# A change to a kernel

A Trainium2 kernel in raw Bass. Each change is traced through the code before it is run; then its result is given, and at the end why.

## The inputs

From the reference program:

~~~python
kernel_name = 'mk_lm_tower_d1_tok_ids768_r4_c7bfab'
~~~

The reference program's inputs, by name, type and shape:

~~~text
x: int32 [32, 128]
mask_BS_i1_0: int32 [32, 128]
pos_BS: int32 [32, 128]
L0_tok_word_emb: float32 [30522, 192]
L0_tok_pos_emb: float32 [128, 192]
L0_tok_type_emb: float32 [2, 192]
L0_tok_gamma: float32 [192]
L0_tok_beta: float32 [192]
L0_attn_Wk: float32 [192, 192]
L0_attn_Wq: float32 [192, 192]
L0_attn_Wv: float32 [192, 192]
L0_ffn_router_w: float32 [8, 192]
L0_ffn_w1: float32 [8, 512, 192]
L0_ffn_w2: float32 [8, 192, 512]
~~~

## The kernel

This version passes the check below. Parts that the changes do not touch are left out, as marked.

~~~python
import concourse.bass as bass
from concourse import mybir
from contextlib import ExitStack
def tower_kernel(nc, ids, pt_rows, word_emb, pos_emb, type_emb, gamma, beta,
                 wq, wk, wv_t, router_t, w1_t, w2_t, out):
    fp32, fp16, bf16, i32, u32 = (mybir.dt.float32, mybir.dt.float16, mybir.dt.bfloat16,
                                  mybir.dt.int32, mybir.dt.uint32)
    ALU = mybir.AluOpType
    ACT = mybir.ActivationFunctionType
    AX = mybir.AxisListType.X
    P = 128
    D = word_emb.shape[1]
    D2 = D - P
    TILES = ids.shape[1]
# ... lines 15 to 18 left out
    TOP = 2
    CH = 4
    CHUNKS = TILES // CH
    PAIRS = TILES // 2
# ... lines 23 to 25 left out
    SLOTS = (TOP * TOKENS + E * (P - 1)) // P
# ... lines 27 to 29 left out
    TRASH = PADS * TOP * P
    LEAD = 2
    ctx = ExitStack()
    with ctx:
# ... lines 34 to 38 left out
        y_rows = nc.dram_tensor("y_rows", (TOP * TOKENS + TRASH, D), fp32, kind="Internal").ap()
# ... lines 40 to 53 left out
        before = sb("before", [P, P], bf16)
        ones_b = sb("ones_b", [P, P], bf16)
        mean_w = sb("mean_w", [P, P])
        ones_f = sb("ones_f", [P, P])
        part = sb("part", [P, 2])
        part_i = sb("part_i", [P, 2], i32)
# ... lines 60 to 64 left out
        ids_sb = sb("ids_sb", [P, TILES], i32)
# ... lines 66 to 69 left out
        pt_ids = [sb(f"pt_ids{n}", [P, 2, CH * P], i32) for n in range(2)]
# ... lines 71 to 104 left out
        x2 = sb("x2", [P, CH, D])
        rows = [sb(f"rows{n}", [P, CH, ROW], fp16) for n in range(4)]
        x2T = sb("x2T", [P, CH, 3, P], fp16)
        rt_f = sb("rt_f", [P, 2, E])
        rt = sb("rt", [P, 4, E], fp16)
# ... lines 110 to 115 left out
        idxf = sb("idxf", [P, CH, TOP])
        picked = sb("picked", [P, TOP, TILES, E])
        top_p = sb("top_p", [P, TOP, TILES])
        marks = sb("marks", [P, CH + 1, E], bf16)
        place = sb("place", [P, CH, E])
        place_k = sb("place_k", [P, TOP, CH, E])
        slot_f = sb("slot_f", [P, TOP, CH])
        slot = [sb(f"slot{n}", [P, TOP, CH], i32) for n in range(2)]
# ... lines 124 to 126 left out
        sqs = sb("sqs", [P, 7])
        scale_i = sb("scale_i", [P, 4, 2], i32)
        scale = sb("scale", [P, 8])
        cnt = sb("cnt", [P, E])
        cnt_i = sb("cnt_i", [P, E], i32)
# ... lines 132 to 136 left out
        e_i = sb("e_i", [P, SLOTS], i32)
        row_i = sb("row_i", [P, SLOTS], i32)
        base_i = sb("base_i", [P, E], i32)
# ... lines 140 to 144 left out
        y_sb = [carve((D,)) for n in range(4)]
        y_to = [sb(f"y_to{n}", [P, 1], i32) for n in range(4)]
        imp = sb("imp", [P, E])
        bal = sb("bal", [P, TOP, TILES, E])
        wgt = sb("wgt", [P, TOP, TILES])
        wsum = sb("wsum", [P, TILES])
        junk = [bal[:].rearrange("p k t e -> p (k t e)").bitcast(bf16)[:, n * I:(n + 1) * I] for n in range(2)]
        word_f = word[:].rearrange("p t d -> p (t d)")
        n_pads = PADS * ROW // 2
        pads = word_f[:, 0:n_pads].rearrange("p (n r) -> p n r", n=PADS)
        passed = word_f[:, n_pads:n_pads + SLOTS * E].rearrange("p (t e) -> p t e", e=E)
        BACK = 2
# ... lines 157 to 168 stand in the diff
        s_w1in, s_w2in, s_rin = sem("w1_in"), sem("w2_in"), sem("router_in")
        s_word = [sem(f"words_in{n}") for n in range(2)]
        s_pt = [sem(f"pt_ids_in{n}") for n in range(2)]
        s_const = sem("const_ready")
        s_vc, s_ac, s_gc = sem("vector_step"), sem("squares_done"), sem("gpsimd_step")
        s_ac2 = sem("scalar_step")
        s_alone = sem("waits_alone")
        s_tab = sem("tables_ready")
        s_wqk, s_wqk_sb = sem("wqk_done"), sem("wqk_ready")
        s_oh, s_emb, s_embadd = sem("onehot_ready"), sem("emb_done"), sem("emb_added")
        s_wv, s_hv, s_coef = sem("word_variances_ready"), sem("h_variances_ready"), sem("coefs_ready")
        s_wg, s_hg, s_bg = sem("word_guesses_ready"), sem("h_guesses_ready"), sem("batch_guesses_ready")
        s_rowvar, s_bv = sem("rowvar_ready"), sem("batch_var_done")
        s_r2v, s_r2 = sem("second_variances_ready"), sem("second_guesses_ready")
        s_r2c, s_x2 = sem("second_coefs_ready"), sem("x2_ready")
# ... lines 184 to 189 left out
        s_lgx, s_ex, s_mk, s_rk = sem("logits_shifted"), sem("exp_ready"), sem("marks_ready"), sem("ranks_done")
        s_slot = sem("slots_ready")
        s_scat = [sem(f"scattered{n}") for n in range(4)]
        s_sq, s_sqs, s_scale = sem("squares_ready"), sem("squares_summed"), sem("scale_ready")
        s_whi, s_wlo = sem("w_high_ready"), sem("w_low_ready")
# ... lines 195 to 204 left out
        class Steps:
            def __init__(self, eng, s):
                self.eng, self.s, self.n = eng, s, 0
            def did(self, ins):
                self.n += 1
                ins.then_inc(self.s, 1)
                return self.n
            def wait(self, link=None):
                self.eng.wait_ge(self.s, self.n if link is None else link)
        def alone(eng):
            eng.sem_inc(s_alone, 1)
        def need(eng, s, n):
            if n > 0:
                eng.wait_ge(s, n)
        def mm(out_, lhsT, rhs, start, stop):
            return nc.tensor.matmul(out_, lhsT, rhs, start=start, stop=stop)
# ... lines 221 to 230 left out
        def _(sp):
# ... lines 232 to 236 left out
            def chunk_ids(k):
                need(sp, s_oh, k - 1)
# ... lines 239 to 246 left out
            sp.dma_start(rt_f[:, 0, :], router_t[0:P, :]).then_inc(s_rin, 16)
            sp.dma_start(rt_f[0:D2, 1, :], router_t[P:D, :]).then_inc(s_rin, 16)
            sp.dma_start(rt_f[D2:P, 1, :], router_t[P:D, :]).then_inc(s_rin, 16)
# ... lines 250 to 253 left out
            for k in range(2, CHUNKS):
                chunk_ids(k)
            sp.wait_ge(s_wlo, 2)
# ... lines 257 to 267 left out
            for n in range(4):
                sp.wait_ge(s_scat[n], 16 * TOP * CH * (CHUNKS // 4))
# ... lines 270 to 278 left out
            y_v = y_rows[0:TOP * TOKENS, :].rearrange("(b p k) d -> p b (k d)", p=P, k=TOP)
            for g in range(TILES // BACK):
                need(sp, s_fin, g - backs + 1)
# ... lines 282 to 286 left out
        def _(pool):
# ... lines 288 to 297 left out
            links.did(gp.memset(ones_f[:], 1.0))
# ... lines 299 to 309 left out
            for dst, pat, mult in ((iota_e[:], [[1, E]], 0), (token2[:], [[2 * P, TILES]], 2),
                                   (base[:], [[REGION, E]], 0), (tile_no[:], [[1, SLOTS]], 0)):
                links.did(gp.iota(dst, pat, base=0, channel_multiplier=mult,
                                  allow_small_or_imprecise_dtypes=True))
            links.wait()
            gp.nop().then_inc(s_const, 1)
            pool.wait_ge(s_ids, 16)
            def words(c):
                need(pool, s_word[c % 2], 16 * CH * (c // 2))
                for t in range(c * CH, (c + 1) * CH):
                    gp.indirect_dma_start(word[:, t, :], None, word_emb,
                                          bass.IndirectOffsetOnAxis(ids_sb[:, t:t + 1], 0))\
                      .then_inc(s_word[c % 2], 16)
            words(0)
            words(1)
            for c in range(2, CHUNKS):
# ... lines 326 to 332 stand in the diff
                    links.did(gp.iota(pads[:, :, D + 1], [[TOP * P, PADS]], base=TOP * TOKENS, channel_multiplier=TOP,
                                      allow_small_or_imprecise_dtypes=True))
                    links.wait()
                    gp.nop().then_inc(s_pads, 1)
                pool.wait_ge(s_slot, r + 1)
                for k in range(TOP):
                    for t in range(CH):
                        gp.indirect_dma_start(sorted_rows, bass.IndirectOffsetOnAxis(slot[r % 2][:, k, t:t + 1], 0),
                                              rows[n][:, t, :], None).then_inc(s_scat[n], 16)
            with pool.Fori(0, SLOTS // 4) as i:
                for q in range(4):
# ... lines 344 to 348 left out
        def _(pe):
# ... lines 350 to 352 left out
            def multiply_wq_wk():
                pe.wait_ge(s_attw, 6 * 16)
                for m, (lo, n) in enumerate(((0, P), (P, D2))):
                    mm(g[0:n, m * D:(m + 1) * D], wq_sb[:, 0, lo:lo + n], wk_sb[:, 0, :], True, False)
                    last = mm(g[0:n, m * D:(m + 1) * D], wq_sb[0:D2, 1, lo:lo + n], wk_sb[0:D2, 1, :], False, True)
                last.then_inc(s_wqk, 1)
            def embed(k, q):
                if q == 0:
                    pe.wait_ge(s_oh, k + 1)
                need(pe, s_embadd, 2 * k + q)
                for u in range(2):
                    dst = emb[:, u * D:(u + 1) * D]
                    t = slice((2 * q + u) * P, (2 * q + u + 1) * P)
                    for n in range(3):
                        mm(dst, onehot[:, 0, t], tab_p[n][:, 0, :], n == 0, False)
                    last = mm(dst, onehot[:, 1, t], type_p[:], False, True)
# ... lines 369 to 375 stand in the diff
                pe.wait_ge(s_xn, j + 1)
                need(pe, s_xtsb, j)
                for u in range(2):
                    nc.tensor.transpose(xt[:, u * P:(u + 1) * P], xn[par][:, u, 0:P], ident[:])
                    last = nc.tensor.transpose(xt[0:D2, (2 + u) * P:(3 + u) * P], xn[par][:, u, P:D], ident[:])
                last.then_inc(s_xt, 1)
            def project(j):
                par = j % 2
                if j == 0:
                    pe.wait_ge(s_wqk_sb, 1)
                pe.wait_ge(s_xtsb, j + 1)
                need(pe, s_gsb, j)
                for m, (lo, n) in enumerate(((0, P), (P, D2))):
                    dst = g[0:n, m * 2 * P:(m + 1) * 2 * P]
                    mm(dst, wqk[:, 0, lo:lo + n], xnT[par][:, 0, :], True, False)
                    last = mm(dst, wqk[0:D2, 1, lo:lo + n], xnT[par][0:D2, 1, :], False, True)
                last.then_inc(s_g, 1)
                need(pe, s_vsb, j)
                for u in range(2):
                    dst = v[:, u * D:(u + 1) * D]
                    mm(dst, xnT[par][:, 0, u * P:(u + 1) * P], wv_sb[:, 0, :], True, False)
                    last = mm(dst, xnT[par][0:D2, 1, u * P:(u + 1) * P], wv_sb[0:D2, 1, :], False, True)
                last.then_inc(s_v, 1)
            def scores(j):
                par = j % 2
                pe.wait_ge(s_gsb, j + 1)
                need(pe, s_ptsb, j)
                for u in range(2):
                    dst, c = s[:, u * P:(u + 1) * P], slice(u * P, (u + 1) * P)
                    mm(dst, gT[par][:, 0, c], xnT[par][:, 0, c], True, False)
                    last = mm(dst, gT[par][0:D2, 1, c], xnT[par][0:D2, 1, c], False, True)
# ... lines 407 to 412 left out
            def attend(j):
                par = j % 2
                need(pe, s_res, j)
                if j == 0:
                    pe.wait_ge(s_sqs, 2)
                    mm(o[:, 2 * D:2 * D + 1], ones_f[:], sqs[:, 1:2], True, True)
                pe.wait_ge(s_ptsb, j + 1)
                pe.wait_ge(s_vsb, j + 1)
                for u in range(2):
                    last = mm(o[:, u * D:(u + 1) * D], prT[par][:, u, :], v_sb[par][:, u, :], True, True)
                last.then_inc(s_o, 1)
            x2t = x2t_b[:].bitcast(fp16)
            def transpose_rows(r, q):
                pe.wait_ge(s_rows, r + 1)
                need(pe, s_x2tsb, 2 * r + q)
                for u in range(2):
                    for k in range(3):
                        at = (3 * u + k) * P
                        last = nc.tensor.transpose(x2t[:, at:at + P],
                                                   rows[r % 4][:, 2 * q + u, k * P:(k + 1) * P], ident16[:])
                last.then_inc(s_x2t, 1)
            def logits(r):
                need(pe, s_slot, r)
                need(pe, s_bg, min(r + 5, CHUNKS))
                for t in range(CH):
                    pe.wait_ge(s_x2tsb, 2 * r + t // 2 + 1)
                    for k, (a, b) in enumerate(((0, 0), (1, 0), (0, 1), (2, 2), (2, 3))):
                        last = mm(small[:, t * E:(t + 1) * E], x2T[:, t, a, :], rt[:, b, :], k == 0, k == 4)
# ... lines 441 to 459 stand in the diff
                    mm(o[:, 2 * D:2 * D + 1], ones_f[:], sqs[:, 2:3], True, True).then_inc(s_sq, 1)
                if pair(j):
                    scores(j)
# ... lines 463 to 468 stand in the diff
                        project(j + 1)
                    if chunk(c - 2):
                        transpose_rows(c - 2, 0)
                    if pair(j):
                        transpose_p(j)
                    if chunk(c - 2):
                        transpose_rows(c - 2, 1)
                    if pair(j + 2):
                        transpose_xn(j + 2)
# ... lines 478 to 489 stand in the diff
                        transpose_p(j)
                    if pair(j + 2):
                        transpose_xn(j + 2)
            pe.wait_ge(s_slot, CHUNKS)
            mm(bank[7][:, 0:TILES * E], ones_f[:], probs[:].rearrange("p t e -> p (t e)"), True, True)\
                .then_inc(s_imp, 1)
            xt_b = bank[0][:].bitcast(fp16)
            h_b, ht_b, y_b = [bank[1], bank[2]], [bank[3], bank[4]], [bank[5], bank[6]]
            for x in (s_xft,):
                pe.sem_inc(x, 4)
            for x in (s_h1, s_ht, s_y):
# ... lines 501 to 507 left out
            def experts(t, q, r):
# ... lines 509 to 523 left out
                if not fixed or 1 <= t <= SLOTS:
# ... lines 525 to 527 left out
                    for k, (a, b) in enumerate(((0, 0), (1, 0), (0, 1), (2, 2), (2, 3))):
                        last = mm(h_b[(q - 1) % 2][:], xT[(q - 1) % 2][:, a, :],
# ... lines 530 to 537 left out
                if not fixed or 3 <= t:
                    e = loaded[0][4 + q - 3]
                    par = (q - 3) % 2
                    if fixed and t == 3:
                        pe.wait_ge(s_wlo, 3)
                    pe.wait_ge(s_lo, t - 3 + 1 + LEAD)
                    pe.wait_ge(s_ysb, t - 5 + 1 + LEAD)
                    for c in range(IC):
                        at = e * (IC * 2 * D) + c * 2 * D
                        mm(y_b[par][:, 0:2 * D], hT[par][:, 0, c, :], w2_f[:, bass.ds(at, 2 * D)], c == 0, False)
                        last = mm(y_b[par][:, 0:D], hT[par][:, 1, c, :], w2_f[:, bass.ds(at, D)], False, c == IC - 1)
                    last.then_inc(s_y, 1)
            pe.wait_ge(s_plan, 1)
            pe.wait_ge(s_wlo, 2)
# ... lines 552 to 554 left out
        def _(dve):
# ... lines 556 to 558 left out
            def newton(n, link, var, eps_value, done):
                y, t = root_0[:, n, :], root_t[:, n, :]
                if link == 0:
                    return did(ve.scalar_tensor_tensor(out=t, in0=y, scalar=-0.5, in1=y, op0=ALU.mult, op1=ALU.mult))
                wait(done)
                if link == 1:
                    return did(ve.scalar_tensor_tensor(out=t, in0=var, scalar=eps_value, in1=t, op0=ALU.add, op1=ALU.mult))
                return did(ve.scalar_tensor_tensor(out=root[:, n, :], in0=t, scalar=1.5, in1=y, op0=ALU.add, op1=ALU.mult))
# ... lines 567 to 569 left out
            did(ve.tensor_tensor(tab_r[:], tab[:], tab_p[0][:], ALU.subtract)); wait()
            did(ve.tensor_copy(tab_p[1][:], tab_r[:])); wait()
            did(ve.tensor_tensor(tab_r[:], tab_r[:], tab_p[1][:], ALU.subtract)); wait()
# ... lines 573 to 578 left out
            ve.nop().then_inc(s_tab, 1)
            dve.wait_ge(s_gb, 32)
            u0, sh = scale_i, 23
            sc = scale[:].bitcast(i32)
            def exponent(dst, src, mul, add):
                did(ve.tensor_scalar(dst, src, mul, add, ALU.mult, ALU.add)); wait()
                did(ve.tensor_scalar(dst, dst, sh, None, ALU.arith_shift_left)); wait()
            def exponent_of(n):
                u = u0[:, n, 0:1]
                did(ve.tensor_copy(sqs[:, 3 + n:4 + n], bank[4][:, 2 * D:2 * D + 1])); wait()
                did(ve.tensor_scalar(u, sqs[:, 3 + n:4 + n].bitcast(i32), 24, None, ALU.logical_shift_right)); wait()
                return u
            def low(dst, src, hi, by):
                return ve.scalar_tensor_tensor(out=dst, in0=src, scalar=by, in1=hi, op0=ALU.mult, op1=ALU.subtract)
            def sum_squares(n, squares, cols):
                dve.wait_ge(s_ac, squares)
                ve.reduce_sum(sqs[:, n:n + 1], sq[:, n, 0:cols], axis=AX).then_inc(s_sqs, 1)
            def w1_scales():
                u = exponent_of(1)
                exponent(sc[:, 0:1], u, -1.0, 202.0)
                exponent(sc[:, 1:2], u, 1.0, 52.0)
                exponent(sc[:, 4:5], u, -1.0, 198.0)
                exponent(sc[:, 5:6], u, 1.0, 56.0)
                ve.nop().then_inc(s_scale, 1)
            def w2_scales():
                u = exponent_of(2)
                exponent(sc[:, 2:3], u, -1.0, 202.0)
                exponent(sc[:, 3:4], u, 1.0, 52.0)
                did(ve.tensor_tensor(scale[:, 6:7], scale[:, 3:4], scale[:, 5:6], ALU.mult)); wait()
                ve.nop().then_inc(s_scale, 1)
            def keep_wqk():
# ... lines 610 to 612 left out
                ve.nop().then_inc(s_wqk_sb, 1)
            w2_s = stage[:].rearrange("p e a i -> p (e a i)")[:, 0:E * IC * D].rearrange("p (e c d) -> p e c d", e=E, c=IC)
            def weights(j, part):
                if j == 0 and part == 0:
                    sum_squares(1, 17, 16)
                if W1_HIGH < j <= W1_HIGH + 8 and part % 2 == 0:
                    if part == 0:
                        dve.wait_ge(s_whi, j - W1_HIGH)
                    n = 2 * (j - W1_HIGH - 1) + part // 2
                    e, k = n // 2, n % 2
                    done = did(low(w1[:, e, 2 * k + 1, :], stage[:, e, k, :], w1[:, e, 2 * k, :], scale[:, 0:1]))
                    if n == 15:
                        wait(done)
                        ve.nop().then_inc(s_wlo, 1)
                if j == W2_SUM - 1 and part == 3:
                    sum_squares(2, 33, 16)
# ... lines 629 to 646 stand in the diff
                did(ve.tensor_scalar(onehot[:, 0, :], pt_ids[k % 2][:, 0, :], part[:, 0:1], None, ALU.is_equal))
                ve.tensor_scalar(onehot[:, 1, :], pt_ids[k % 2][:, 1, :], part[:, 1:2], None, ALU.is_equal)\
                    .then_inc(s_oh, 1)
            def add_words(k, q):
                t = CH * k + 2 * q
                dve.wait_ge(s_word[k % 2], 16 * CH * (k // 2 + 1))
                dve.wait_ge(s_emb, 2 * k + q + 1)
                ve.tensor_tensor(word[:, t:t + 2, :], word[:, t:t + 2, :],
                                 bank[5][:, 0:2 * D].rearrange("p (u d) -> p u d", u=2), ALU.add).then_inc(s_embadd, 1)
                return 2 * k + q + 1
            def word_stats(k, q, added):
                dve.wait_ge(s_embadd, added)
# ... lines 659 to 661 left out
            def aggregate(mv, st, done, ready):
                wait(done)
# ... lines 664 to 666 left out
                ve.nop().then_inc(ready, 1)
            def gamma_root(k, link, done=None):
                if link == 0:
                    dve.wait_ge(s_wg, k + 1)
                return newton(0, link, mv_w[:, :, 1], 1e-12, done)
            def gamma_part(k, u):
                for t in (2 * u, 2 * u + 1):
                    last = did(ve.scalar_tensor_tensor(out=word[:, CH * k + t, :], in0=word[:, CH * k + t, :],
                                                       scalar=mv_w[:, t, 0:1], in1=gb[:, 0, :],
                                                       op0=ALU.subtract, op1=ALU.mult))
                return last
            def beta_part(k, u, done):
                wait(done)
                for t in (2 * u, 2 * u + 1):
                    last = did(ve.scalar_tensor_tensor(out=h[:, CH * k + t, :], in0=word[:, CH * k + t, :],
                                                       scalar=root[:, 0, t:t + 1], in1=gb[:, 1, :],
                                                       op0=ALU.mult, op1=ALU.add))
                return last
            def h_stats(k, u, done):
                wait(done)
# ... lines 687 to 689 left out
            def row_variance(k, link, done=None):
                if link == 0:
                    dve.wait_ge(s_hv, k + 1)
                    return did(ve.tensor_scalar(var_eps[:], mv_h[:, :, 1], 1e-5, None, ALU.add))
                wait(done)
                if link == 1:
                    return did(ve.reciprocal(root_t[:, 1, :], var_eps[:]))
                ve.tensor_tensor(rowvar[:], root_t[:, 1, :], mv_h[:, :, 1], ALU.mult).then_inc(s_rowvar, 1)
            def coefs(k, link, done=None):
                tiles = slice(CH * k, CH * (k + 1))
                y, t, both = root[:, 1, :], root_t[:, 1, :], root_t[:, 2, :]
                if link == 0:
                    dve.wait_ge(s_hg, k + 1)
                    dve.wait_ge(s_bg, k + 1)
                    did(ve.scalar_tensor_tensor(out=both, in0=batch_var[:], scalar=1e-5, in1=var_eps[:],
                                                op0=ALU.add, op1=ALU.mult))
                    return did(ve.tensor_tensor(y, root_0[:, 1, :], root_0[:, 2, :], ALU.mult))
                wait(done)
                if link == 1:
                    return did(ve.scalar_tensor_tensor(out=t, in0=y, scalar=-0.5, in1=y, op0=ALU.mult, op1=ALU.mult))
                if link == 2:
                    return did(ve.tensor_tensor(t, t, both, ALU.mult))
                if link == 3:
                    return did(ve.scalar_tensor_tensor(out=coef1[:, tiles], in0=t, scalar=1.5, in1=y,
                                                       op0=ALU.add, op1=ALU.mult))
                ve.scalar_tensor_tensor(out=shift1[:, tiles], in0=mv_h[:, :, 0], scalar=-1.0, in1=coef1[:, tiles],
                                        op0=ALU.mult, op1=ALU.mult).then_inc(s_coef, 1)
            def row_max(j):
                dve.wait_ge(s_s, j + 1)
                need(dve, s_p, j - 1)
# ... lines 720 to 724 left out
            def residual(j, done):
# ... lines 726 to 729 left out
                wait(done)
                for u in range(2):
                    last = did(ve.scalar_tensor_tensor(out=h[:, 2 * j + u, :], in0=bank[4][:, u * D:(u + 1) * D],
                                                       scalar=rinv[par][:, u:u + 1], in1=h[:, 2 * j + u, :],
                                                       op0=ALU.mult, op1=ALU.add))
                return last
            def residual_stats(j, done):
                wait(done)
                ve.nop().then_inc(s_res, 1)
# ... lines 739 to 741 left out
            def residual_aggr(j, done):
                wait(done)
                for u in range(2):
                    last = did(ve.bn_aggr(mv2[:, 2 * j + u, :], st2[j % 2][:, u, :]))
                return last
            def residual_end(j, done):
                if j % 2:
                    wait(done)
                    ve.nop().then_inc(s_r2v, 1)
            def second_coefs(r, link, done=None):
                m = mv2[:, CH * r:CH * (r + 1), :]
                if link == 0:
                    dve.wait_ge(s_r2, r + 1)
                if link < 3:
                    return newton(3, link, m[:, :, 1], 1e-5, done)
                wait(done)
# ... lines 758 to 774 stand in the diff
                if link == 0:
                    dve.wait_ge(s_lg, r + 1)
                    return did(ve.tensor_reduce(lmax[:], lgp, axis=AX, op=ALU.max))
                wait(done)
                ve.tensor_tensor(lg[:], lgp, lmax[:].unsqueeze(2).to_broadcast([P, CH, E]), ALU.subtract)\
                    .then_inc(s_lgx, 1)
            def choose(r, link, done=None):
                tiles = slice(CH * r, CH * (r + 1))
                if link == 0:
                    dve.wait_ge(s_ex, r + 1)
                    return did(ve.reduce_sum(esum[:], lg[:], axis=AX))
                wait(done)
                if link == 1:
                    return did(ve.reciprocal(lmax[:], esum[:]))
                if link == 2:
                    return did(ve.tensor_tensor(probs[:, tiles, :], lg[:], lmax[:].unsqueeze(2).to_broadcast([P, CH, E]),
                                                ALU.mult))
                if link == 3:
                    for t in range(CH):
                        last = did(ve.max(top8[:, t, :], probs[:, CH * r + t, :]))
                    return last
                if link == 4:
                    for t in range(CH):
                        last = did(ve.max_index(idx8[:, t, :], top8[:, t, :], probs[:, CH * r + t, :]))
                    return last
                if link == 5:
                    return did(ve.tensor_copy(idxf[:], idx8[:, :, 0:TOP]))
                if link == 6:
                    for k in range(TOP):
                        did(ve.tensor_tensor(picked[:, k, tiles, :], iota_e[:].unsqueeze(1).to_broadcast([P, CH, E]),
                                             idxf[:, :, k:k + 1].to_broadcast([P, CH, E]), ALU.is_equal))
                    meta = rows[r % 4][:].bitcast(fp32)
                    did(ve.tensor_copy(meta[:, :, D], idxf[:, :, 0]))
                    did(ve.tensor_copy(meta[:, :, D + 1], token2[:, tiles]))
                    return did(ve.tensor_copy(top_p[:, :, tiles].rearrange("p k t -> p t k"), top8[:, :, 0:TOP]))
                ve.tensor_tensor(marks[:, 0:CH, :], picked[:, 0, tiles, :], picked[:, 1, tiles, :], ALU.add)\
                    .then_inc(s_mk, 1)
            def find_places(r, link, done=None):
                tiles = slice(CH * r, CH * (r + 1))
                rk = bank[7][:, AT_RANKS:AT_RANKS + (CH + 1) * E].rearrange("p (t e) -> p t e", e=E)
                if link == 0:
                    dve.wait_ge(s_rk, r + 1)
                    return did(ve.tensor_tensor(place[:], rk[:, 0:CH, :], base[:].unsqueeze(1).to_broadcast([P, CH, E]),
                                                ALU.add))
                wait(done)
                if link == 1:
                    for k in range(TOP):
                        did(ve.tensor_tensor(place_k[:, k, :, :], place[:], picked[:, k, tiles, :], ALU.mult))
                    return did(ve.tensor_tensor(base[:], base[:], rk[:, CH, :], ALU.add))
                if link == 2:
                    return did(ve.reduce_sum(slot_f[:], place_k[:], axis=AX))
# ... lines 826 to 855 stand in the diff
                weights(j, 1)
                if attn: residual_end(j - 1, at_r)
                if embed: word_stats(c + 4, 0, added)
                weights(j, 2)
                if pair(j + 1):
                    row_max(j + 1)
# ... lines 862 to 868 stand in the diff
                if norm: at_b1 = beta_part(c + 3, 1, at_b0)
                if second: at_2 = second_coefs(c - 1, 2, at_2)
                if attn: at_r = invert(j - 1)
                if norm: h_stats(c + 3, 0, at_b0)
                if second: second_coefs(c - 1, 3, at_2)
# ... lines 874 to 887 stand in the diff
                    need(dve, s_coef, c + 3)
                    aggregate(mv_h, st_h, at_h, s_hv)
                if attn: at_r = residual_aggr(j - 1, at_r)
                weights(j, 1)
                if embed: added = add_words(c + 4, 1)
                if attn: residual_end(j - 1, at_r)
                if router: at_l = shift_logits(c - 2, 0)
                if embed: at_e = word_stats(c + 4, 1, added)
                if router: shift_logits(c - 2, 1, at_l)
                if embed: aggregate(mv_w, st_w, at_e, s_wv)
                if chunk(c + 5):
                    one_hots(c + 5)
# ... lines 900 to 913 stand in the diff
                    odd_step(j, j // 2)
            wait()
            did(ve.tensor_copy(base_i[:], base[:])); wait()
            ve.nop().then_inc(s_base, 1)
            did(ve.tensor_scalar(cnt[:], iota_e[:], float(-REGION), float(P - 1), ALU.mult, ALU.add)); wait()
            did(ve.tensor_tensor(cnt_i[:], base[:], cnt[:], ALU.add)); wait()
            did(ve.tensor_scalar(cnt_i[:], cnt_i[:], 7, None, ALU.logical_shift_right)); wait()
            did(ve.tensor_copy(tiles_e[:], cnt_i[:])); wait()
            did(ve.tensor_tensor(upto[:], upto[:], tiles_e[:].unsqueeze(1).to_broadcast([P, E, E]), ALU.mult))
            did(ve.tensor_scalar(jump[:], tiles_e[:], float(-P), float(REGION), ALU.mult, ALU.add)); wait()
            did(ve.reduce_sum(last_e[:], upto[:], axis=AX)); wait()
# ... lines 925 to 928 left out
            did(ve.tensor_tensor(passed, passed, jump[:].unsqueeze(1).to_broadcast([P, SLOTS, E]), ALU.mult)); wait()
            did(ve.tensor_copy(e_i[:], e_f[:]))
            did(ve.reduce_sum(row_f[:], passed, axis=AX)); wait()
            did(ve.scalar_tensor_tensor(out=row_i[:], in0=tile_no[:], scalar=float(P), in1=row_f[:],
                                        op0=ALU.mult, op1=ALU.add)); wait()
            ve.nop().then_inc(s_plan, 1)
            for e in range(E):
                dve.wait_ge(s_whi, 8 + e + 1)
                done = did(low(w2[:, e, :, 1, :], w2_s[:, e], w2[:, e, :, 0, :], scale[:, 2:3]))
            wait(done)
            ve.nop().then_inc(s_wlo, 1)
# ... lines 940 to 942 left out
            did(ve.tensor_scalar(imp[:], imp[:], -1.0, 1.0 - 0.9, ALU.add, ALU.mult)); wait()
            did(ve.tensor_scalar(imp[:], imp[:], 1.0, 0.01, ALU.add, ALU.add)); wait()
            for k in range(TOP):
                did(ve.tensor_tensor(bal[:, k], picked[:, k], imp[:].unsqueeze(1).to_broadcast([P, TILES, E]), ALU.mult))
# ... lines 947 to 949 left out
            did(ve.tensor_tensor(wgt[:], wgt[:], top_p[:], ALU.mult)); wait()
            did(ve.tensor_tensor(wsum[:], wgt[:, 0, :], wgt[:, 1, :], ALU.add)); wait()
            did(ve.reciprocal(wsum[:], wsum[:])); wait()
            did(ve.tensor_tensor(wgt[:], wgt[:], wsum[:].unsqueeze(1).to_broadcast([P, TOP, TILES]), ALU.mult)); wait()
# ... lines 954 to 956 left out
            def experts(t, q, r):
                fixed = isinstance(t, int)
                if not fixed or t >= 3:
# ... lines 960 to 962 left out
                    ve.scalar_tensor_tensor(out=y_sb[m][:], in0=bank[5 + m % 2][:, 0:D], scalar=scale[:, 6:7],
                                            in1=y_lo[m % 2][:], op0=ALU.mult, op1=ALU.add).then_inc(s_ysb, 1)
# ... lines 965 to 970 left out
                if not fixed or 1 <= t <= SLOTS:
                    par = (q - 1) % 2
                    dve.wait_ge(s_hi, t)
                    ve.scalar_tensor_tensor(out=hT[par][:, 1, :, :], in0=bank[3 + par][:].rearrange("p (c k) -> p c k", c=IC),
                                            scalar=scale[:, 4:5], in1=hT[par][:, 0, :, :],
                                            op0=ALU.mult, op1=ALU.subtract).then_inc(s_lo, 1)
            run_experts(dve, experts)
            for g in range(TILES // BACK):
                dve.wait_ge(s_back[g % backs], 16 * (g // backs + 1))
                done = [None] * BACK
                for k in range(TOP):
                    for u in range(BACK):
                        t = BACK * g + u
                        if k > 0:
                            wait(done[u])
                        done[u] = did(ve.scalar_tensor_tensor(out=h[:, t, :], in0=back[g % backs][:, u, k, :],
                                                              scalar=wgt[:, k, t:t + 1], in1=h[:, t, :],
                                                              op0=ALU.mult, op1=ALU.add))
                wait()
                ve.nop().then_inc(s_fin, 1)
        @block.scalar
        def _(act):
# ... lines 993 to 997 left out
            def guess(n, var, eps_col, done):
                links.did(ac.activation(root_ln[:, n, :], var, ACT.Ln, bias=eps[:, eps_col:eps_col + 1])); links.wait()
                ac.activation(root_0[:, n, :], root_ln[:, n, :], ACT.Exp, scale=-0.5).then_inc(done, 1)
# ... lines 1001 to 1006 left out
            def batch_guess(k):
                act.wait_ge(s_bv, k + 1)
                links.did(ac.copy(batch_var[:], bank[7][:, AT_BATCH:AT_BATCH + CH])); links.wait()
                guess(2, batch_var[:], 1, s_bg)
# ... lines 1011 to 1013 left out
            def normalise(j):
                act.wait_ge(s_coef, j // 2 + 1)
                need(act, s_xt, j - 1)
# ... lines 1017 to 1021 left out
            def keep_xnT(j):
                act.wait_ge(s_xt, j + 1)
                need(act, s_s, j - 1)
                need(act, s_v, j - 1)
                ac.copy(xnT[j % 2][:, 0, :], bank[0][:, 0:2 * P])
                ac.copy(xnT[j % 2][0:D2, 1, :], bank[0][0:D2, 2 * P:4 * P]).then_inc(s_xtsb, 1)
            def keep_g(j):
                act.wait_ge(s_g, j + 1)
                need(act, s_s, j - 1)
                ac.copy(gT[j % 2][:, 0, :], bank[1][:, 0:2 * P])
                ac.copy(gT[j % 2][0:D2, 1, :], bank[1][0:D2, 2 * P:4 * P]).then_inc(s_gsb, 1)
            def keep_v(j):
                act.wait_ge(s_v, j + 1)
                need(act, s_o, j - 1)
                ac.copy(v_sb[j % 2][:].rearrange("p u d -> p (u d)"), bank[2][:, 0:2 * D]).then_inc(s_vsb, 1)
            def softmax(j):
                par = j % 2
                act.wait_ge(s_max, j + 1)
                need(act, s_pt_, j - 1)
                need(act, s_res, j - 1)
# ... lines 1042 to 1045 left out
            def keep_pT(j):
                act.wait_ge(s_pt_, j + 1)
                need(act, s_o, j - 1)
                ac.copy(prT[j % 2][:].rearrange("p u k -> p (u k)"), bank[3][:, 2 * P:4 * P]).then_inc(s_ptsb, 1)
            def second_norm(r):
                act.wait_ge(s_r2c, r + 1)
                need(act, s_rows, r)
                for t in range(CH):
                    last = ac.activation(x2[:, t, :], h[:, CH * r + t, :], ACT.Identity, scale=root[:, 3, t:t + 1],
                                         bias=shift2[:, t:t + 1])
                last.then_inc(s_x2, 1)
            def keep_x2T(r, q):
                need(act, s_lg, r)
# ... lines 1059 to 1061 left out
            def exp_logits(r):
                act.wait_ge(s_lgx, r + 1)
                ac.activation(lg[:], lg[:], ACT.Exp, scale=scale[:, 7:8]).then_inc(s_ex, 1)
# ... lines 1065 to 1088 left out
                        square_w2(n)
            nc.scalar.preload_act_table_set("natural_log_exp_and_others")
            act.wait_ge(s_eps, 2)
            act.wait_ge(s_rin, 48)
            ac.activation(junk[0][:, 0:2 * E], rt_f[:].rearrange("p a e -> p (a e)"), ACT.Square,
                          accum_out=sq[:, 0, 0:1]).then_inc(s_ac, 1)
            for j in STEPS:
                c = j // 2
                if pair(j):
                    softmax(j)
                if j % 2 == 0:
                    if chunk(c + 3):
# ... lines 1101 to 1108 stand in the diff
                if pair(j + 2):
                    normalise(j + 2)
                if j % 2 == 0:
                    if chunk(c - 2):
                        keep_x2T(c - 2, 0)
                if pair(j):
                    keep_pT(j)
                if j % 2 == 0 and chunk(c - 2):
                    keep_x2T(c - 2, 1)
                if pair(j + 2):
# ... lines 1119 to 1124 stand in the diff
                    else:
                        second_norm(c - 1)
                weights(j)
            act.wait_ge(s_scale, 2)
            for e in range(E):
                ac.activation(w2[:, e, :, 0, :], w2_s[:, e], ACT.Copy, scale=scale[:, 2:3]).then_inc(s_whi, 1)
            nc.scalar.preload_act_table_set("silu_and_others")
            for x in (s_xftsb, s_hs):
                act.sem_inc(x, LEAD)
            def experts(t, q, r):
                fixed = isinstance(t, int)
                if not fixed or 1 <= t <= SLOTS:
# ... lines 1137 to 1170 left out
    E, I, D = L0_ffn_w1.shape
# ... lines 1172 to 1196 left out
~~~

## The check

Each version is built for the chip and then run in the instruction-level simulator with its race detector on. The run must end, and the outputs must be finite and agree with the reference within bounds. A version can fail by a data race, a semaphore race, a deadlock, NaN or inf, wrong values, a read of memory that it has not written, or a refusal by the build. The simulator fills memory that was never written with NaN and refuses most reads of bytes that still belong to an earlier tile.

## Change 1, to the kernel above

~~~diff
--- before.py
+++ after.py
@@ -157,12 +157,13 @@
         backs = TILES // (TOP * BACK)
         back = [word[:, TOP * BACK * n:TOP * BACK * (n + 1), :].rearrange("p (b k) d -> p b k d", k=TOP)
                 for n in range(backs)]
-        STEPS = range(-8, PAIRS + 6)
+        STEPS = range(-8, PAIRS + 5)
         def chunk(k):
             return 0 <= k < CHUNKS
         def pair(j):
             return 0 <= j < PAIRS
         W1_HIGH, W2_SQUARES, W2_SUM = 2, 12, 17
+        ROUTER_SUM = -2
         AT_RANKS, AT_BATCH = CH * E, (2 * CH + 1) * E
         bank = [ctx.enter_context(nc.psum_tensor(f"bank{n}", [P, 512], fp32)) for n in range(8)]
         s_ids, s_small, s_attw, s_gb = sem("ids_in"), sem("small_in"), sem("attn_w_in"), sem("gb_in")
@@ -326,7 +327,7 @@
                 words(c)
             for r in range(CHUNKS):
                 n = r % 4
-                if r == CHUNKS - 4:
+                if r == CHUNKS - 5:
                     pool.wait_ge(s_rowvar, CHUNKS)
                     links.did(gp.memset(pads, 0.0))
                     links.wait()
@@ -369,7 +370,7 @@
                 last.then_inc(s_emb, 1)
             def batch_mean(k):
                 pe.wait_ge(s_rowvar, k + 1)
-                need(pe, s_lgx, k - 5 + 1)
+                need(pe, s_slot, k - 5 + 1)
                 mm(small[:, AT_BATCH:AT_BATCH + CH], mean_w[:], rowvar[:], True, True).then_inc(s_bv, 1)
             def transpose_xn(j):
                 par = j % 2
@@ -441,19 +442,20 @@
                 last.then_inc(s_lg, 1)
             def ranks(r):
                 pe.wait_ge(s_mk, r + 1)
-                need(pe, s_bg, min(r + 6, CHUNKS))
+                need(pe, s_lgx, min(r + 2, CHUNKS))
                 at = AT_RANKS
                 mm(small[:, at:at + (CH + 1) * E], before[:], marks[:].rearrange("p t e -> p (t e)"), True, False)
                 for t in range(CH):
                     last = mm(small[:, at + (t + 1) * E:at + (CH + 1) * E], ones_b[:],
                               marks[:, t:t + 1, :].to_broadcast([P, CH - t, E]), False, t == CH - 1)
                 last.then_inc(s_rk, 1)
-            pe.wait_ge(s_sqs, 1)
-            mm(o[:, 2 * D:2 * D + 1], ones_f[:], sqs[:, 0:1], True, True).then_inc(s_sq, 1)
             for j in STEPS:
                 c = j // 2
                 if j == -3:
                     multiply_wq_wk()
+                if j == ROUTER_SUM:
+                    pe.wait_ge(s_sqs, 1)
+                    mm(o[:, 2 * D:2 * D + 1], ones_f[:], sqs[:, 0:1], True, True).then_inc(s_sq, 1)
                 if j == W2_SUM:
                     pe.wait_ge(s_sqs, 3)
                     need(pe, s_res, PAIRS)
@@ -463,6 +465,8 @@
                 if pair(j - 1):
                     attend(j - 1)
                 if j % 2 == 0:
+                    if chunk(c - 3):
+                        ranks(c - 3)
                     if chunk(c + 4):
                         embed(c + 4, 0)
                     if pair(j + 1):
@@ -478,12 +482,10 @@
                     if chunk(c + 2):
                         batch_mean(c + 2)
                 else:
-                    if chunk(c - 3):
-                        ranks(c - 3)
+                    if chunk(c + 4):
+                        embed(c + 4, 1)
                     if pair(j + 1):
                         project(j + 1)
-                    if chunk(c + 4):
-                        embed(c + 4, 1)
                     if chunk(c - 2):
                         logits(c - 2)
                     if pair(j):
@@ -629,18 +631,18 @@
                 if j == W2_SUM and part == 0:
                     dve.wait_ge(s_sq, 2)
                     w2_scales()
-            sum_squares(0, 1, 1)
-            dve.wait_ge(s_sq, 1)
-            u = exponent_of(0)
-            exponent(sqs[:, 6:7].bitcast(i32), u, -1.0, 202.0)
-            exponent(sc[:, 7:8], u, 1.0, 52.0)
-            for k in range(2):
-                did(ve.tensor_scalar(rt[:, 2 * k, :], rt_f[:, k, :], sqs[:, 6:7], None, ALU.mult))
-            wait()
-            for k in range(2):
-                did(low(rt[:, 2 * k + 1, :], rt_f[:, k, :], rt[:, 2 * k, :], sqs[:, 6:7]))
-            wait()
-            ve.nop().then_inc(s_wlo, 1)
+            def router_parts():
+                dve.wait_ge(s_sq, 1)
+                u = exponent_of(0)
+                exponent(sqs[:, 6:7].bitcast(i32), u, -1.0, 202.0)
+                exponent(sc[:, 7:8], u, 1.0, 52.0)
+                for k in range(2):
+                    did(ve.tensor_scalar(rt[:, 2 * k, :], rt_f[:, k, :], sqs[:, 6:7], None, ALU.mult))
+                wait()
+                for k in range(2):
+                    did(low(rt[:, 2 * k + 1, :], rt_f[:, k, :], rt[:, 2 * k, :], sqs[:, 6:7]))
+                wait()
+                ve.nop().then_inc(s_wlo, 1)
             def one_hots(k):
                 need(dve, s_emb, 2 * k)
                 dve.wait_ge(s_pt[k % 2], 16 * (k // 2 + 1))
@@ -758,17 +760,20 @@
                 ve.scalar_tensor_tensor(out=shift2[:], in0=m[:, :, 0], scalar=-1.0, in1=root[:, 3, :],
                                         op0=ALU.mult, op1=ALU.mult).then_inc(s_r2c, 1)
             segs = ((0, P, 0, P), (P, D, 2 * P, 2 * P + D2))
-            def row_parts(r):
+            def row_parts(r, link, done=None):
                 row = rows[r % 4]
-                dve.wait_ge(s_x2, r + 1)
-                need(dve, s_scat[r % 4], 16 * TOP * CH * (r // 4))
-                for a, b, lo, hi in segs:
-                    last = did(ve.tensor_copy(row[:, :, lo:hi], x2[:, :, a:b]))
-                wait(last)
-                for a, b, lo, hi in segs:
-                    last = did(ve.tensor_tensor(row[:, :, lo + b - a:hi + b - a], x2[:, :, a:b], row[:, :, lo:hi],
-                                                ALU.subtract))
-                wait(last)
+                if link == 0:
+                    dve.wait_ge(s_x2, r + 1)
+                    need(dve, s_scat[r % 4], 16 * TOP * CH * (r // 4))
+                    for a, b, lo, hi in segs:
+                        last = did(ve.tensor_copy(row[:, :, lo:hi], x2[:, :, a:b]))
+                    return last
+                wait(done)
+                if link == 1:
+                    for a, b, lo, hi in segs:
+                        last = did(ve.tensor_tensor(row[:, :, lo + b - a:hi + b - a], x2[:, :, a:b], row[:, :, lo:hi],
+                                                    ALU.subtract))
+                    return last
                 ve.nop().then_inc(s_rows, 1)
             def shift_logits(r, link, done=None):
                 lgp = bank[7][:, 0:CH * E].rearrange("p (t e) -> p t e", t=CH)
@@ -826,30 +831,26 @@
                 need(dve, s_scat[(r - 2) % 4], 16 * TOP * CH * ((r - 2) // 4 + 1))
                 ve.tensor_copy(slot[r % 2][:], slot_f[:]).then_inc(s_slot, 1)
             def even_step(j, c):
-                router, attn, batch, norm, embed = chunk(c - 3), pair(j - 1), chunk(c + 2), chunk(c + 3), chunk(c + 4)
+                places, attn, batch, norm, embed = chunk(c - 3), pair(j - 1), chunk(c + 2), chunk(c + 3), chunk(c + 4)
                 last_pair = j == PAIRS
                 if last_pair: at_r = residual_aggr(j - 1, residual_stats(j - 1, residual(j - 1, invert(j - 1))))
                 if last_pair: residual_end(j - 1, at_r)
                 attn = attn and not last_pair
-                if router: at_c = choose(c - 3, 0)
                 if batch: at_v = row_variance(c + 2, 0)
-                if router: at_c = choose(c - 3, 1, at_c)
+                if norm: at_g = gamma_root(c + 3, 0)
                 if batch: at_v = row_variance(c + 2, 1, at_v)
-                if router: at_c = choose(c - 3, 2, at_c)
+                if norm: at_g = gamma_root(c + 3, 1, at_g)
                 if batch: row_variance(c + 2, 2, at_v)
-                if norm: at_g = gamma_root(c + 3, 0)
-                if router: at_c = choose(c - 3, 3, at_c)
-                if norm: at_g = gamma_root(c + 3, 1, at_g)
-                if router: at_c = choose(c - 3, 4, at_c)
                 if norm: at_g = gamma_root(c + 3, 2, at_g)
-                if router: at_c = choose(c - 3, 5, at_c)
                 if attn: at_r = invert(j - 1)
                 weights(j, 0)
-                if router: at_c = choose(c - 3, 6, at_c)
+                if places: at_f = find_places(c - 3, 0)
                 if attn: at_r = residual(j - 1, at_r)
-                if router: choose(c - 3, 7, at_c)
+                if places: at_f = find_places(c - 3, 1, at_f)
                 if norm: gamma_part(c + 3, 0)
+                if places: at_f = find_places(c - 3, 2, at_f)
                 if attn: at_r = residual_stats(j - 1, at_r)
+                if places: find_places(c - 3, 3, at_f)
                 if norm: gamma_end[0] = gamma_part(c + 3, 1)
                 if attn: at_r = residual_aggr(j - 1, at_r)
                 if embed: added = add_words(c + 4, 0)
@@ -862,7 +863,7 @@
                 weights(j, 3)
             def odd_step(j, c):
                 second, attn, batch, norm, embed = chunk(c - 1), pair(j - 1), chunk(c + 2), chunk(c + 3), chunk(c + 4)
-                places, router = chunk(c - 3), chunk(c - 2)
+                router = chunk(c - 2)
                 if second: at_2 = second_coefs(c - 1, 0)
                 if norm: at_b0 = beta_part(c + 3, 0, gamma_end[0])
                 if second: at_2 = second_coefs(c - 1, 1, at_2)
@@ -874,14 +875,10 @@
                 if batch: at_k = coefs(c + 2, 0)
                 if norm: at_h = h_stats(c + 3, 1, at_b1)
                 if batch: at_k = coefs(c + 2, 1, at_k)
-                if places: at_f = find_places(c - 3, 0)
                 if batch: at_k = coefs(c + 2, 2, at_k)
-                if places: at_f = find_places(c - 3, 1, at_f)
                 if batch: at_k = coefs(c + 2, 3, at_k)
-                if places: at_f = find_places(c - 3, 2, at_f)
                 if batch: coefs(c + 2, 4, at_k)
                 if attn: at_r = residual(j - 1, at_r)
-                if places: find_places(c - 3, 3, at_f)
                 weights(j, 0)
                 if attn: at_r = residual_stats(j - 1, at_r)
                 if norm:
@@ -900,14 +897,28 @@
                 weights(j, 2)
                 if pair(j + 1):
                     row_max(j + 1)
-                if second:
-                    row_parts(c - 1)
+                if second: at_p = row_parts(c - 1, 0)
+                if router: at_c = choose(c - 2, 0)
+                if second: at_p = row_parts(c - 1, 1, at_p)
+                if router: at_c = choose(c - 2, 1, at_c)
+                if second: row_parts(c - 1, 2, at_p)
+                if router:
+                    at_c = choose(c - 2, 2, at_c)
+                    at_c = choose(c - 2, 3, at_c)
+                    at_c = choose(c - 2, 4, at_c)
+                    at_c = choose(c - 2, 5, at_c)
+                    at_c = choose(c - 2, 6, at_c)
+                    choose(c - 2, 7, at_c)
                 weights(j, 3)
             one_hots(0)
             gamma_end = [None]
             for j in STEPS:
-                if j == -3:
+                if j == ROUTER_SUM - 1:
+                    sum_squares(0, 1, 1)
+                if j == -2:
                     keep_wqk()
+                if j == ROUTER_SUM + 1:
+                    router_parts()
                 if j % 2 == 0:
                     even_step(j, j // 2)
                 else:
@@ -1101,8 +1112,6 @@
                         embedding_guess(c + 3)
                     if chunk(c + 2):
                         first_guess(c + 2)
-                    if chunk(c - 3):
-                        exp_logits(c - 3)
                 if pair(j + 1):
                     keep_g(j + 1)
                     keep_v(j + 1)
@@ -1119,6 +1128,8 @@
                     keep_xnT(j + 2)
                 if j % 2 == 0 and chunk(c + 2):
                     batch_guess(c + 2)
+                if j % 2 and chunk(c - 2):
+                    exp_logits(c - 2)
                 if chunk(c - 1):
                     if j % 2 == 0:
                         second_guess(c - 1)
~~~

### Trace

1. The hunks, in order.
 - `STEPS` ends at `PAIRS + 4` instead of `PAIRS + 5`; `ROUTER_SUM = -2` is new.
 - GpSimd: the pads block (`pads`, an alias of `word`) moves from `r == CHUNKS - 4` to `CHUNKS - 5`.
 - PE `batch_mean`: the wait on `s_lgx` becomes one on `s_slot` (bank 7).
 - PE `ranks`: the wait on `s_bg` becomes `need(pe, s_lgx, min(r + 2, CHUNKS))` (bank 7).
 - PE: the router square sum (bank 4, `s_sq`) moves from before the loop to step -2.
 - PE: `ranks(c - 3)` moves from odd steps to the even step before; `embed(c + 4, 1)` moves ahead of `project`.
 - DVE: the router scaling becomes `router_parts()`, called at step -1; `sum_squares(0, 1, 1)` goes to step -3; `keep_wqk` to step -2.
 - DVE: `row_parts` is split into links 0, 1, 2 (`rows`, `s_rows`).
 - DVE: `choose` moves from even (chunk c-3) to the odd step before (chunk c-2); `find_places` moves from odd to even.
 - ACT: `exp_logits` moves from even (c-3) to odd (c-2).

2. Sizes. `W2_SUM` is 17 and asks for `s_res` at `PAIRS`. `CHUNKS` is a multiple of 4, since `16 * TOP * CH * (CHUNKS // 4)` is awaited for each of four buffers. The value itself is in omitted lines. `PAIRS = 16`, `CHUNKS = 8` fits, and serves for numbers below; nothing rests on more than `CHUNKS >= 2`. New steps are then -8 to 20. The last `ranks(7)` and `find_places(7)` need c = 10, j = 20, which is included. The last `choose(7)` and `logits(7)` need c = 9, j = 19. The shorter range closes.

3. Pads. With 8 chunks the block runs at r = 3 and waits for `s_rowvar` at 8. `row_variance(7)` is at c = 5, j = 10. Does something before j = 10 need chunk 3's scatter? Its slots come only from `find_places(3)` at j = 12, so nothing earlier can. `row_parts(4)` at j = 11 needs chunk 0's scatter, which GpSimd issues before r = 3. Are the `word` bytes free? `beta_part(7)` at j = 9 is the last printed reader, and `h_stats` waits for it before the variance. This closes.

4. Router sum. DVE at j = -3 runs `sum_squares(0, 1, 1)`, giving `s_sqs = 1`; PE at j = -2 waits for 1 and multiplies into bank 4, raising `s_sq` to 1; DVE at j = -1 waits for that. DVE at j = -2 runs `keep_wqk`, served by PE's `multiply_wq_wk` at j = -3. Can bank 4 be overwritten while `exponent_of(0)` reads it? The next PE write is `attend(0)` at j = 1, which waits `s_sqs` at 2. That second increment comes from `weights(0, 0)` on DVE after `router_parts`, whose copy was waited for. `rt` and `scale[:, 7:8]` are finished at j = -1. `logits(0)` at j = 5 reaches PE through `s_rows`, incremented later on DVE after waits, so `rt` is written first. Closed.

5. `row_parts` and `choose` at odd j = 5 (c = 2). DVE order is `shift_logits(0, 0)`, `shift_logits(0, 1)`, later `row_parts(1, 0)`, `choose(0, 0)`. ACT order is `exp_logits(0)`, then `second_norm(1)`. `exp_logits(0)` waits `s_lgx >= 1`, already raised; `second_norm(1)` waits `s_r2c`, raised from `second_coefs(1, 3)` earlier on DVE in that step. So `row_parts(1, 0)`, waiting `s_x2 >= 2`, is served. `choose(0, 6)` writes metadata in `rows[0]`, while `row_parts(1)` writes `rows[1]`. Links keep the `wait(done)` between write and read. `choose(0, 7)` then raises `s_mk` to 1. Closed.

6. `batch_mean(k)` at even j has k = c + 2 and asks `s_slot >= c - 2`, which `find_places(c - 3, 3)` gives in the same even step on DVE. It follows `ranks(c - 3)` on PE, so it depends on that one completing; by itself its order is sound.

7. Now `ranks`. It waits
 `pe.wait_ge(s_mk, r + 1)` and `need(pe, s_lgx, min(r + 2, CHUNKS))`.
 Who raises `s_lgx`? Only `shift_logits(r, 1)`, through `.then_inc(s_lgx, 1)`, once per chunk in order. `exp_logits(r)` counts it from zero with `act.wait_ge(s_lgx, r + 1)`, so the value r + 2 means chunk r + 1 has been shifted.

8. First trip. `ranks(0)` stands at c = 3, j = 6, in the even branch. It asks `s_lgx >= min(2, 8) = 2`, that is, `shift_logits(1, 1)` complete. That runs on DVE at odd j = 7 (`router = chunk(c - 2)`, c = 3). Its link 0 has `dve.wait_ge(s_lg, r + 1)` with r = 1, so `s_lg >= 2`. The increment comes from `logits(1)`, which PE runs at odd j = 7.

9. Is `logits(1)` possibly ahead of `ranks(0)` on PE? `logits(c - 2)` appears only in the odd branch: j = 5 gives chunk 0, j = 7 chunk 1. The even branch of j = 6 holds `ranks(0)` before `embed`. A semaphore wait in PE's stream holds what follows it; the Trainium skill's TensorE page states that matmuls stay in program order and only weight loads are pulled ahead. So `logits(1)` cannot be passed forward.

10. Could the wait be met otherwise? A second route is closed too: `logits(1)` has `need(pe, s_slot, 1)`, and `s_slot = 1` comes from `find_places(0, 3)`, whose link 0 waits `s_rk >= 1`, raised by `ranks(0)`. DVE itself stops at j = 6 in `find_places(0, 0)`, before it reaches `shift_logits(1)`. The cycle is PE `ranks(0)` → DVE `shift_logits(1, 1)` → PE `logits(1)`, plus DVE held on `s_rk`. In the old placement, `ranks` waited on `s_bg` for a batch guess already issued, so no such cycle existed.

11. Does anything fail before j = 6? Bank 7 up to then: `logits(0)` at j = 5 waits `s_bg >= 5`, so ACT's read for batch chunk 4 is over. `batch_mean(4)` at j = 4 asks for no slot (`k - 4 = 0`) and precedes the first logits. Nothing else writes the bank while DVE reads `lgp` at j = 5: the next PE writer is `ranks(0)`, which also waits `s_mk`. No earlier race appears.

12. Ranking: the wait for `s_lgx >= 2` inside `ranks(0)` at j = 6 cannot be met on any schedule, since its only source is behind it on PE. The router move, pads move and chain splits all closed. Forecast: the run stops with PE, DVE and then the other engines waiting for ever.

Verdict before the run: it deadlocks (chance of passing: 2 in 100).

### Result

The version deadlocked.

~~~text
DeadlockException: Deadlock detected!
simulate(): machine quiescent with 16 timeline(s) still parked — deadlock:
  Core 0: PE waits for DVE, DVE waits for PE.
  The program has branches, so an instruction said to be still to come may never run.
  Core 0: PE is stuck at I-1128 (Matmult, kernel.py:221): logits_shifted (Sem154) is 1 and must be >= 2. DVE I-3256 (TensorTensor, kernel.py:784) would add 1, but comes 66 instructions after I-3156, where DVE is stuck; 6 more instructions would add to it.
  Core 0: DVE is stuck at I-3156 (TensorTensor, kernel.py:822): ranks_done (Sem157) is 0 and must be >= 1. PE I-1132 (Matmult, kernel.py:221) would add 1, but comes 4 instructions after I-1128, where PE is stuck; 7 more instructions would add to it.
  Core 0: ACT is stuck at I-4522 (EventSemaphore, just before kernel.py:1042): g_done (Sem139) is 7 and must be >= 8. PE I-1148 (Matmult, kernel.p
~~~

## Trying a fix

Steps 7 to 10 found this. PE is held in `ranks(0)` with `logits_shifted` at 1 of 2, DVE on `ranks_done` at 0 of 1. The repair must ask only for chunk r's shift, count `r + 1`; `logits(r)` already waited for `s_bg`, covering ACT's read of bank 7.

~~~diff
--- before.py
+++ after.py
@@ -443,5 +443,5 @@
             def ranks(r):
                 pe.wait_ge(s_mk, r + 1)
-                need(pe, s_lgx, min(r + 2, CHUNKS))
+                pe.wait_ge(s_lgx, r + 1)
                 at = AT_RANKS
                 mm(small[:, at:at + (CH + 1) * E], before[:], marks[:].rearrange("p t e -> p (t e)"), True, False)
~~~

`ranks(0)` at j = 6 now asks for the one increment that `shift_logits(0, 1)` gave at j = 5. The next increment needs `logits(1)`, later on PE, so it is ordered after the wait. ACT's batch read stays covered by `min(r + 5, CHUNKS)` in `logits`. A second fault beyond j = 6 could still show, as the run never got there; the moved waits of the later steps count out on the printed lines, so a pass is likely. Chance of passing: 90 in 100.

The patched version passed the check.

The patched version passes, so the run confirms the cycle and shows no second fault behind it in the simulator; it was not run on a chip. It is a cure, and nothing of the change is given up. "The repair must ask only for chunk r's shift" is too strong: no wait on `s_lgx` is needed there, because `s_mk` at `r + 1` follows `choose(r, 0)`, hence `exp_logits(r)` and that shift. The new line adds no order.

## Why change 1 failed

The rule: a wait can be met only by an increment that does not depend on an instruction behind that wait on its own engine. It rests on PE's program order, which the Trainium skill's TensorE page gives for matmuls. Before the change, `ranks(r)` stood in the odd step and asked `s_bg` for a batch guess whose `batch_mean` PE had already issued. A chip would hang in the same cycle (not run).

The trace in hindsight. The forecast before the run was right. Steps 8 to 10 decided it, and they hold. Step 2's "nothing rests on more than `CHUNKS >= 2`" holds for the cycle but is too wide for step 3: at 4 chunks the pads block, at `r == CHUNKS - 5`, would not run at all. Step 2's `CHUNKS = 8` was an assumption, since the value is in left-out lines; the message supports it, with 1 reached, 1 pending and "6 more instructions" making 8. Step 11's claim of no earlier failure agrees with the stop at j = 6. The patched version bears out, in the simulator and for all the hunks together, that the router move, the pads move and the shorter `STEPS` close.

To carry over. When a wait is moved in one engine's stream, or its semaphore or count is altered, find the increment that reaches the count and check that it does not depend on an instruction now behind the wait on that same engine.
